# A change to a kernel

A Trainium2 kernel in Tile for eight cores. Each change is traced through the code before it is run; then its result is given, and at the end why.

## The inputs

From the reference program:

~~~python
kernel_name = 'mk_cond_resid_d2_seqx_r4_e79297'
~~~

The reference program's inputs, by name, type and shape, before any split over the cores:

~~~text
x: bfloat16 [128, 64, 256]
cond_2048: bfloat16 [128, 512]
L0_cond_W_in: bfloat16 [1024, 256]
L0_cond_W_conv: bfloat16 [512, 1, 4]
L0_cond_b_conv: bfloat16 [512]
L0_cond_ln_g: bfloat16 [512]
L0_cond_ln_b: bfloat16 [512]
L0_cond_W_xproj: bfloat16 [48, 512]
L0_cond_W_dt: bfloat16 [16, 16]
L0_cond_b_dt: bfloat16 [16]
L0_cond_A_log: bfloat16 [16]
L0_cond_D: bfloat16 [512]
L0_cond_W_out: bfloat16 [256, 512]
L1_cond_q_weight: bfloat16 [256, 256]
L1_cond_k_weight: bfloat16 [256, 256]
L1_cond_v_weight: bfloat16 [256, 256]
L1_cond_w_weight: bfloat16 [256, 256]
L1_cond_u_weight: bfloat16 [256, 256]
~~~

## The kernel

This version passes the check below. Parts that the changes do not touch are left out, as marked.

~~~python
from contextlib import ExitStack
import numpy as np
import concourse.bass as bass
from concourse import mybir
from concourse.act_funcs import IDENTITY_SAT15_5
from concourse.dve_ops import TENSOR_ADD_SAT
F32 = mybir.dt.float32
F16 = mybir.dt.float16
BF = mybir.dt.bfloat16
AF = mybir.ActivationFunctionType
ALU = mybir.AluOpType
AX = mybir.AxisListType
# ... lines 13 to 16 left out
def host_constants():
# ... lines 18 to 21 left out
    mask8 = np.broadcast_to(mask8, (128, 8, 16)).reshape(128, 128)
    selT = (tokt[:, None] == np.arange(16)[None, :]).astype(np.float32)
    mbn = (np.arange(128)[:, None] // 16 == np.arange(8)[None, :]).astype(np.float32)
    nsel = (np.arange(128)[:, None] % 16 == np.arange(16)[None, :]).astype(np.float32)
    par = (np.arange(128) // 16) % 4
    parm = (par[:, None] == np.arange(4)[None, :]).astype(np.float32)
    c32 = np.concatenate([mask8, selT, mbn, nsel, parm], 1).astype(np.float32)
# ... lines 29 to 50 left out
def kernel(tc, ins, outs):
# ... lines 52 to 54 left out
    V, S, T, G, Y = nc.vector, nc.scalar, nc.tensor, nc.gpsimd, nc.sync
# ... lines 56 to 60 left out
    scrX = nc.dram_tensor("x1scr", [16, 64, 256], F16)
    def row(name):
        return ins[name][:].rearrange("(o d) -> o d", o=1)
    es = ExitStack()
    P = es.enter_context(tc.tile_pool(name="persist", bufs=1))
    esS = ExitStack()
    PS = esS.enter_context(tc.tile_pool(name="scanp", bufs=1))
    esA = ExitStack()
    PA = esA.enter_context(tc.tile_pool(name="pha", bufs=1))
    k32 = P.tile([128, 172], F32, name="k32")
    k16 = P.tile([128, 1216], F16, name="k16")
    win = PA.tile([128, 8, 256], BF, name="win")
    wc = PA.tile([128, 4, 4], BF, name="wc")
    wv = ins["L0_cond_W_in"][:, :].rearrange("(c p) i -> p c i", p=128)
    G.dma_start(out=k16[:], in_=d16[:, :])
    Y.dma_start(out=win[:, 0:4], in_=wv[:, 0:4])
    S.dma_start(out=wc[:], in_=ins["L0_cond_W_conv"][:, :, :].rearrange("(c p) o k -> p c (o k)", p=128))
    xt = [[P.tile([128, 256], BF, name=f"xt{s}{k}") for k in range(4)] for s in range(2)]
    def load_x(eng, s, k):
        eng.dma_start(out=xt[s][k][:], in_=x[8 * s:8 * s + 8, 16 * k:16 * k + 16, :].rearrange("b t i -> t b i"))
    load_x(S, 0, 0)
    load_x(Y, 1, 0)
    temb = PA.tile([64, 512], BF, name="temb")
    S.dma_start(out=temb[:], in_=cond[:, :].unsqueeze(0).broadcast_to([4, 16, 512]))
    load_x(Y, 0, 1)
    bconv = PA.tile([128, 512], BF, name="bconv")
    G.dma_start(out=bconv[64:65, :], in_=row("L0_cond_b_conv"))
    load_x(Y, 1, 1)
    wx = PA.tile([48, 512], BF, name="wx")
    wx3 = PA.tile([16, 512], BF, name="wx3")
    wdt = PA.tile([16, 16], BF, name="wdt")
    G.dma_start(out=wx[:], in_=ins["L0_cond_W_xproj"][:, :])
    G.dma_start(out=wx3[:], in_=ins["L0_cond_W_xproj"][32:48, :])
    G.dma_start(out=wdt[:], in_=ins["L0_cond_W_dt"][:, :])
    lng = PA.tile([128, 512], BF, name="lng")
    lnb = PA.tile([128, 512], BF, name="lnb")
    Y.dma_start(out=lng[:], in_=row("L0_cond_ln_g").broadcast_to([128, 512]))
    Y.dma_start(out=lnb[:], in_=row("L0_cond_ln_b").broadcast_to([128, 512]))
    bdtA = PA.tile([128, 2, 16], BF, name="bdtA")
    G.dma_start(out=bdtA[:, 0, :], in_=row("L0_cond_b_dt").broadcast_to([128, 16]))
    G.dma_start(out=bdtA[:, 1, :], in_=row("L0_cond_A_log").broadcast_to([128, 16]))
    G.dma_start(out=k32[:], in_=d32[:, :])
    for k in range(2, 4):
        for s in range(2):
            load_x(Y, s, k)
    Y.dma_start(out=win[:, 4:8], in_=wv[:, 4:8])
    I16 = k16[:, 0:128]
    selt = k16[:, 128:640].rearrange("p (s f c) -> p s f c", s=2, f=2)
    cum = k16[0:4, 640:704]
    oh4 = k16[0:4, 704:1216]
    m8 = k32[:, 0:128].rearrange("p (b n) -> p b n", b=8)
    selT32 = k32[:, 128:144]
    mbn = k32[:, 144:152]
    nsel = k32[:, 152:168]
    parmask = k32[:, 168:172]
    Dcol = PA.tile([128, 4], BF, name="Dcol")
    G.dma_start(out=Dcol[:], in_=ins["L0_cond_D"][:].rearrange("(c p) -> p c", p=128))
    wo = PA.tile([128, 2, 512], BF, name="wo")
    wat = PA.tile([128, 5, 2, 256], BF, name="wat")
    for i, nm in enumerate(("q", "k", "v", "w", "u")):
        Y.dma_start(out=wat[:, i], in_=ins[f"L1_cond_{nm}_weight"][:, :].rearrange("(c p) i -> p c i", p=128))
    s12 = PA.tile([16, 512], BF, name="s12")
    Y.dma_start(out=s12[:], in_=cond[:, :])
    Y.dma_start(out=wo[:], in_=ins["L0_cond_W_out"][:, :].rearrange("(c p) i -> p c i", p=128))
    s1rep = P.tile([128, 2, 256], BF, name="s1rep")
    for s in range(2):
        Y.dma_start(out=s1rep[:, s, :], in_=cond[8 * s:8 * s + 8, 0:256].unsqueeze(0).broadcast_to([16, 8, 256]))
    ohrt = P.tile([128, 2, 512], F16, name="ohrt")
    V.memset(ohrt[:], 0.0)
    Y.dma_start(out=ohrt[0:16], in_=dohr[:, :].rearrange("p (r c) -> p r c", r=2))
    woT = P.tile([128, 4, 256], BF, name="woT")
    waT = P.tile([128, 5, 2, 256], BF, name="waT")
    qs = P.tile([128, 2, 16], F32, name="qs")
    vs = P.tile([128, 2, 16], F32, name="vs")
    wurep = P.tile([128, 8, 512], F16, name="wurep")
    qT = P.tile([128, 2, 2, 8, 64], F16, name="qT")
    km = P.tile([128, 2, 4, 2, 8, 64], F16, name="km")
    vsT = P.tile([128, 2, 2, 8, 64], F16, name="vsT")
    vd = P.tile([128, 16, 272], F16, name="vd")
    x1n = P.tile([128, 8, 256], F16, name="x1n")
    nhalf = P.tile([128, 2], F32, name="nhalf")
    V.memset(nhalf[:], -0.5)
    half = P.tile([128, 2], F32, name="half")
    V.memset(half[:], 0.5)
    zero16 = P.tile([128, 16], F32, name="zero16")
    V.memset(zero16[:], 0.0)
# ... lines 147 to 153 stand in the diff
    xn = [[PS.tile([128, 512], F16, name=f"xn{s}{k}") for k in range(4)] for s in range(2)]
    Sst = [[None] * 4 for s in range(2)]
    Cb = [[PS.tile([128, 16, 8], F16, name=f"Cb{s}{k}") for k in range(4)] for s in range(2)]
    a1T = [PS.tile([128, 16], F32, name=f"a1T{k}") for k in range(4)]
    Pc = [PS.tile([128, 16], F32, name=f"Pc{k}") for k in range(4)]
    iP = [PS.tile([128, 16], F32, name=f"iP{k}") for k in range(4)]
    Lp = [PS.tile([128, 2, 16], F32, name=f"Lp{k}") for k in range(4)]
    yg = [PS.tile([128, 4, 2, 128], F16, name=f"yg{k}") for k in range(4)]
    Irep = PS.tile([128, 128, 16], F16, name="Irep")
    bd = [PS.tile([128, 2, 16], F16, name=f"bd{k}") for k in range(4)]
    xT = PA.tile([128, 2, 2, 536], BF, name="xT")
    V.memset(xT[:, :, :, 0:24], 0.0)
    R = PA.tile([128, 512], F16, name="R")
    V.memset(R[:], 0.0)
    wcT = PA.tile([128, 2, 4, 512], BF, name="wcT")
    wgT = PA.tile([128, 2, 512], BF, name="wgT")
    wxT = PA.tile([128, 4, 48], F16, name="wxT")
    winT = PA.tile([128, 2, 512], BF, name="winT")
    cbc = PA.tile([128, 4, 512], BF, name="cbc")
# ... lines 173 to 178 stand in the diff
    for c in range(4):
        T.transpose(pw[:, c * 128:(c + 1) * 128], wc[:, c, :], Ibf[:])
    wcT4 = wk.tile([4, 512], F16, name="wcT4", bufs=1)
    V.tensor_copy(wcT4[:], pw[:])
    for lag in range(4):
        pb = ps.tile([128, 512], F32, name="xc")
        T.matmul(pb[:], lhsT=oh4[:, (3 - lag) * 128:(4 - lag) * 128], rhs=wcT4[:], start=True, stop=True)
        S.copy(cbc[:, lag, :], pb[:])
    pt = ps.tile([128, 2, 512], BF, name="tp", bufs=2)
    for c in range(4):
        for kc in range(2):
            T.transpose(pt[:, kc, c * 128:(c + 1) * 128], win[:, c, kc * 128:(kc + 1) * 128], Ibf[:])
    V.tensor_copy(winT[:], pt[:])
    for lag in range(4):
        V.tensor_tensor(out=wcT[:, :, lag, :], in0=winT[:], in1=cbc[:, lag:lag + 1, :].broadcast_to([128, 2, 512]), op=ALU.mult)
    def prep_x(k):
        for s in range(2):
            pt = ps.tile([128, 2, 128], BF, name="tp", bufs=2)
            for kc in range(2):
                T.transpose(pt[:, kc, :], xt[s][k][:, kc * 128:(kc + 1) * 128], Ibf[:])
            S.copy(xT[:, :, s, 24 + 128 * k:152 + 128 * k], pt[:])
    prep_x(0)
    pc = ps.tile([64, 512], F32, name="pp", bufs=1)
# ... lines 202 to 208 stand in the diff
            T.transpose(px[:, c, :], wx[:, c * 128:(c + 1) * 128], Ibf[0:48, 0:48])
        V.tensor_copy(wxT[:, :, 0:32], px[:, :, 0:32])
        pd = ps.tile([16, 16], BF, name="sm", bufs=1)
        T.transpose(pd[:], wdt[:], Ibf[0:16, 0:16])
        wdtT = wk.tile([16, 16], BF, name="wdtT", bufs=1)
        V.tensor_copy(wdtT[:], pd[:])
        pd2 = ps.tile([128, 4, 16], F32, name="sm", bufs=1)
        for c in range(4):
            T.matmul(pd2[:, c, :], lhsT=wx3[:, c * 128:(c + 1) * 128], rhs=wdtT[:], start=True, stop=True)
        V.tensor_copy(wxT[:, :, 32:48], pd2[:])
        pt = ps.tile([128, 2, 512], BF, name="tp", bufs=2)
        for c in range(4):
# ... lines 221 to 236 stand in the diff
            first = True
            for lag in range(4):
                for kc in range(2):
                    o = (16 * k + 3 - lag) * 8
                    T.matmul(xc[:], lhsT=xT[:, kc, s, o:o + 128], rhs=wcT[:, kc, lag, :], start=first, stop=False)
                    first = False
# ... lines 243 to 284 stand in the diff
        for s in range(2):
# ... lines 286 to 321 stand in the diff
            for q in range(nch):
                r = slice(q * w, (q + 1) * w)
                eng.tensor_tensor(out=sv[:, r], in0=Irep[:, r], in1=bd[k][:, s, :].unsqueeze(1).broadcast_to([128, w, 16]), op=ALU.mult)
    def gates(s):
        for c in range(4):
            pg = ps.tile([128, 512], F32, name="xc")
            for kc in range(2):
# ... lines 329 to 346 stand in the diff
            T.transpose(pt[:, d, c * 128:(c + 1) * 128], wo[:, c, d * 128:(d + 1) * 128], Ibf[:])
    S.copy(woT[:], pt[:])
    wsq = wk.tile([128, 5, 512], BF, name="wsq", bufs=1)
    for i in range(5):
        pt = ps.tile([128, 2, 256], BF, name="tp", bufs=2)
        for c in range(2):
            for kc in range(2):
                T.transpose(pt[:, kc, c * 128:(c + 1) * 128], wat[:, i, c, kc * 128:(kc + 1) * 128], Ibf[:])
        S.copy(waT[:, i], pt[:])
        wf = waT[:, i].rearrange("p k o -> p (k o)")
        V.tensor_tensor(out=wsq[:, i], in0=wf, in1=wf, op=ALU.mult)
    psq = ps.tile([128, 4, 16], BF, name="tp", bufs=2)
    for c in range(4):
        T.transpose(psq[:, c, :], s12[:, c * 128:(c + 1) * 128], Ibf[0:16, 0:16])
    sT = wk.tile([128, 4, 16], F32, name="sT", bufs=1)
    S.copy(sT[:], psq[:])
    sq = wk.tile([128, 4, 16], BF, name="sq", bufs=1)
    V.tensor_tensor(out=sq[:], in0=sT[:], in1=sT[:], op=ALU.mult)
    pdc = ps.tile([128, 5, 2, 16], F32, name="tp", bufs=2)
    for i in range(5):
        for oc in range(2):
            for kc in range(2):
                T.matmul(pdc[:, i, oc, :], lhsT=wsq[:, i, kc * 256 + oc * 128:kc * 256 + oc * 128 + 128],
# ... lines 370 to 379 stand in the diff
    V.scalar_tensor_tensor(out=qf, in0=dc[:, 0, :], scalar=0.25, in1=dc[:, 1, :], op0=ALU.mult, op1=ALU.mult)
    V.tensor_tensor(out=vf, in0=dc[:, 2, :], in1=sT[:, 2:4, :].rearrange("p a b -> p (a b)"), op=ALU.mult)
    dcw = wk.tile([128, 4, 16], F16, name="dcw", bufs=1)
    V.tensor_copy(dcw[:], dc[:, 3:5, :].rearrange("p a (b c) -> p (a b) c", b=2))
    pwu = ps.tile([16, 4, 128], F16, name="tp", bufs=2)
    for j in range(4):
        T.transpose(pwu[:, j, :], dcw[:, j, :], I16)
    wu16 = wk.tile([16, 512], F16, name="wu16", bufs=1)
    V.tensor_copy(wu16[:], pwu[:].rearrange("p a b -> p (a b)"))
    Y.dma_start(out=scr[:, :], in_=wu16[:])
    sc4 = scr[:, :].rearrange("(p two) i -> two p i", two=2)
    for h in range(2):
# ... lines 392 to 521 stand in the diff
                    T.matmul(pv[64 * l:64 * l + 64, b], lhsT=xlT[:, kc, s, 4 * g + b, :], rhs=wvl[kc][:, :, l, :],
                             start=(kc == 0), stop=(kc == 1), skip_group_check=True, tile_position=(0, 64 * l))
# ... lines 524 to 549 stand in the diff
    obuf = [PO.tile([128, 256], BF, name=f"obuf{p}") for p in range(8)]
    every = [PO.tile([128, 8, 256], BF, name=f"every{p}") for p in range(8)]
    cc = es.enter_context(tc.collective(replica_groups=[list(range(8))], shared_outs=[e[:] for e in every], sems=8))
# ... lines 553 to 562 stand in the diff
                for r in range(2):
# ... lines 564 to 588 stand in the diff
                T.matmul(po[64 * b2:64 * b2 + 64, j], lhsT=pT[:, j, 64 * b2:64 * b2 + 64], rhs=vd[:, 2 * p + b2, j * 34:j * 34 + 34],
                         start=True, stop=True, skip_group_check=True, tile_position=(0, 64 * b2))
        rc = wb.tile([128, 8, 2], F32, name="rc")
# ... lines 592 to 606 stand in the diff
        for oc in range(2):
# ... lines 608 to 629 stand in the diff
~~~

## The check

Each version is built for the chip and then run in the instruction-level simulator with its race detector on. The run must end, and the outputs must be finite and agree with the reference within bounds. A version can fail by a data race, a semaphore race, a deadlock, NaN or inf, wrong values, a read of memory that it has not written, or a refusal by the build. The simulator fills memory that was never written with NaN and refuses most reads of bytes that still belong to an earlier tile. Tile gives a tile its slot at its first write; tiles of one tag take their slots in the order in which the code first writes them, while other ready work may be reordered; a deadlock over slots is found when the kernel is built.

## Change 1, to the kernel above

~~~diff
--- before.py
+++ after.py
@@ -147,7 +147,7 @@
     xlT = P.tile([128, 2, 2, 8, 64], F16, name="xlT")
     mTs = [P.tile([128, 128], F16, name=f"mT{i}") for i in range(2)]
     for m in mTs:
-        V.memset(m[:], 0.0)
+        G.memset(m[:], 0.0)
     gT = PS.tile([128, 4, 2, 512], F16, name="gT")
     xnT = PS.tile([128, 4, 2, 512], F16, name="xnT")
     diagD = PS.tile([128, 4, 128], F16, name="diagD")
@@ -173,6 +173,7 @@
     psA_es = ExitStack()
     ps = psA_es.enter_context(tc.tile_pool(name="psA", bufs=4, space=PSUM))
     wk = esA.enter_context(tc.tile_pool(name="wkA", bufs=3))
+    man = es.enter_context(tc.manual_schedule(engines={mybir.EngineType.PE, mybir.EngineType.Activation, mybir.EngineType.DVE}))
     Ibf = P.tile([128, 128], BF, name="Ibf")
     V.tensor_copy(Ibf[:], I16)
     pw = ps.tile([4, 512], BF, name="sm", bufs=1)
@@ -202,7 +203,6 @@
     T.matmul(pc[:], lhsT=cum, rhs=wcT4[:], start=True, stop=True)
     V.tensor_tensor(out=R[0:64, :], in0=pc[:], in1=temb[:], op=ALU.mult)
     V.tensor_copy(R[64:65, :], bconv[64:65, :])
-    prep_x(1)
     def prep_misc():
         px = ps.tile([128, 4, 48], BF, name="sm", bufs=1)
         for c in range(4):
@@ -221,16 +221,8 @@
             for kc in range(2):
                 T.transpose(pt[:, kc, c * 128:(c + 1) * 128], win[:, 4 + c, kc * 128:(kc + 1) * 128], Ibf[:])
         S.copy(wgT[:], pt[:])
-    negA = PA.tile([128, 16], F32, name="negA")
-    S.activation(negA[:], bdtA[:, 1, :], AF.Tanh)
-    V.tensor_scalar(out=negA[:], in0=negA[:], scalar1=-0.01, scalar2=None, op0=ALU.mult)
-    G.tensor_copy(Irep[:], I16.unsqueeze(2).broadcast_to([128, 128, 16]))
-    Dc32 = wk.tile([128, 4], F32, name="Dc32", bufs=1)
-    G.tensor_copy(Dc32[:], Dcol[:])
-    mvs, rss, xss, pps = {}, {}, {}, {}
+    mvs, rss, xss, pps, sss, sts = {}, {}, {}, {}, {}, {}
     def conv(k):
-        mv = mvs[k] = wk.tile([128, 2, 2], F32, name="mv")
-        rs = rss[k] = wk.tile([128, 2], F32, name="rs")
         xss[k] = []
         for s in range(2):
             xc = ps.tile([128, 512], F32, name="xc")
@@ -243,42 +235,56 @@
             T.matmul(xc[:], lhsT=selt[:, s, min(k, 1), :], rhs=R[:], start=False, stop=True)
             xs = wk.tile([128, 512], F16, name="xs", bufs=6)
             S.activation(xs[:], xc[:], AF.Silu)
+            xss[k].append(xs)
+    def bn(k):
+        mv = mvs[k] = wk.tile([128, 2, 2], F32, name="mv")
+        rs = rss[k] = wk.tile([128, 2], F32, name="rs")
+        for s in range(2):
             st = wk.tile([128, 6], F32, name="st")
-            V.bn_stats(st[:], xs[:])
+            V.bn_stats(st[:], xss[k][s][:])
             V.bn_aggr(mv[:, s, :], st[:])
-            xss[k].append(xs)
         ve = wk.tile([128, 2], F32, name="ve")
         V.tensor_scalar(out=ve[:], in0=mv[:, :, 1], scalar1=1e-5, scalar2=None, op0=ALU.add)
         G.tensor_tensor(out=rs[:], in0=ve[:], in1=nhalf[:], op=ALU.pow)
-    def normalize(k):
+    def nrm(k):
         mv, rs = mvs[k], rss[k]
-        ss = wk.tile([128, 2], F32, name="ss")
-        pp = ps.tile([128, 2, 48], F32, name="pp", bufs=1)
-        for s in range(2):
-            xq = xn[s][k]
+        for s in range(2):
             xh = wk.tile([128, 512], F16, name="xh", bufs=3)
             V.tensor_scalar(out=xh[:], in0=xss[k][s][:], scalar1=mv[:, s, 0:1], scalar2=rs[:, s:s + 1], op0=ALU.subtract, op1=ALU.mult)
-            (V if k == 0 else G).tensor_tensor(out=xh[:], in0=xh[:], in1=lng[:], op=ALU.mult)
-            V.tensor_tensor(out=xq[:], in0=xh[:], in1=lnb[:], op=ALU.add)
+            V.tensor_tensor(out=xh[:], in0=xh[:], in1=lng[:], op=ALU.mult)
+            V.tensor_tensor(out=xn[s][k][:], in0=xh[:], in1=lnb[:], op=ALU.add)
+    def sqr(k):
+        ss = sss[k] = wk.tile([128, 2], F32, name="ss")
+        for s in range(2):
             junk = wk.tile([128, 512], F16, name="junk", bufs=2)
-            S.activation(junk[:], xq[:], AF.Square, accum_out=ss[:, s:s + 1])
+            S.activation(junk[:], xn[s][k][:], AF.Square, accum_out=ss[:, s:s + 1])
+    def tr(k):
+        for s in range(2):
             ptx = ps.tile([128, 4, 128], F16, name="tp", bufs=2)
             for c in range(4):
-                T.transpose(ptx[:, c, :], xq[:, c * 128:(c + 1) * 128], I16)
+                T.transpose(ptx[:, c, :], xn[s][k][:, c * 128:(c + 1) * 128], I16)
             S.copy(xnT[:, :, s, k * 128:(k + 1) * 128], ptx[:])
+    def xp(k):
+        pp = ps.tile([128, 2, 48], F32, name="pp", bufs=1)
+        for s in range(2):
             for c in range(4):
                 T.matmul(pp[:, s, :], lhsT=xnT[:, c, s, k * 128:(k + 1) * 128], rhs=wxT[:, c, :], start=(c == 0), stop=(c == 3))
         nm = wk.tile([128, 2], F32, name="nm")
-        V.tensor_scalar(out=nm[:], in0=ss[:], scalar1=1.0, scalar2=None, op0=ALU.min)
+        V.tensor_scalar(out=nm[:], in0=sss[k][:], scalar1=1.0, scalar2=None, op0=ALU.min)
         G.tensor_tensor(out=nm[:], in0=nm[:], in1=half[:], op=ALU.pow)
         pc = wk.tile([128, 2, 48], F32, name="pc")
         V.tensor_copy(pc[:], pp[:])
         a = wk.tile([128, 2, 16], F32, name="a")
         V.tensor_tensor(out=a[:], in0=pc[:, :, 32:48], in1=bdtA[:, 0:1, :].broadcast_to([128, 2, 16]), op=ALU.add)
         S.activation(a[:], a[:], AF.Tanh)
-        pps[k] = (pc, nm, a)
-    def coefs(k):
-        pp, nm, a = pps[k]
+        Ecs = []
+        for s in range(2):
+            Ec = wk.tile([128, 8, 16], F16, name="Ec", bufs=4)
+            V.tensor_tensor(out=Ec[:], in0=pc[:, s, 16:32].unsqueeze(1).broadcast_to([128, 8, 16]), in1=m8, op=ALU.mult)
+            Ecs.append(Ec)
+        pps[k] = (pc, nm, a, Ecs)
+    def c1(k):
+        pp, nm, a, Ecs = pps[k]
         V.tensor_tensor(out=a[:], in0=a[:], in1=negA[:].unsqueeze(1).broadcast_to([128, 2, 16]), op=ALU.mult)
         V.tensor_scalar(out=a[:], in0=a[:], scalar1=1.0, scalar2=None, op0=ALU.add)
         pa = ps.tile([128, 2, 16], F32, name="sm", bufs=1)
@@ -286,36 +292,36 @@
             Ea = wk.tile([128, 8, 16], F32, name="Ea")
             V.tensor_tensor(out=Ea[:], in0=m8, in1=a[:, s, :].unsqueeze(1).broadcast_to([128, 8, 16]), op=ALU.mult)
             T.matmul(pa[:, s, :], lhsT=Ea[:].rearrange("p b n -> p (b n)"), rhs=selT32, start=True, stop=True)
-        V.tensor_copy(a1T[k][:], pa[:, 1, :])
-        V.tensor_tensor_scan(out=Pc[k][:], data0=pa[:, 0, :], data1=zero16[:], initial=(1.0 if k == 0 else Pc[k - 1][:, 15:16]),
-                             op0=ALU.mult, op1=ALU.add)
-        V.reciprocal(iP[k][:], Pc[k][:])
-        V.tensor_scalar(out=Lp[k][:, 0, :], in0=iP[k][:], scalar1=10.0, scalar2=None, op0=ALU.mult)
-        V.tensor_scalar(out=Lp[k][:, 1, :], in0=iP[k][:], scalar1=-10.0, scalar2=None, op0=ALU.mult)
-        Fi = wk.tile([128, 16, 8], F32, name="Fi")
-        V.tensor_tensor(out=Fi[:], in0=iP[k][:].unsqueeze(2).broadcast_to([128, 16, 8]), in1=mbn.unsqueeze(1).broadcast_to([128, 16, 8]), op=ALU.mult)
-        pit = ps.tile([128, 16], F32, name="sm", bufs=1)
-        T.matmul(pit[:], lhsT=Fi[:].rearrange("p t b -> p (t b)"), rhs=nsel, start=True, stop=True)
+        sts[k] = pa
+        pcbs = []
+        for s in range(2):
+            pcb = ps.tile([128, 16, 8], F16, name="tp", bufs=2)
+            T.transpose(pcb[:].rearrange("p t b -> p (t b)"), Ecs[s][:].rearrange("p b n -> p (b n)"), I16)
+            pcbs.append(pcb)
         bd32 = wk.tile([128, 2, 16], F32, name="bd32")
         V.tensor_tensor(out=bd32[:], in0=pp[:, :, 0:16], in1=nm[:].unsqueeze(2).broadcast_to([128, 2, 16]), op=ALU.mult)
         ra = wk.tile([128, 16], F32, name="ra")
         V.reciprocal(ra[:], a[:, 1, :])
         V.scalar_tensor_tensor(out=bd[k][:, 1, :], in0=bd32[:, 1, :], scalar=1.55, in1=ra[:], op0=ALU.mult, op1=ALU.mult)
+        V.tensor_scalar(out=Cb[1][k][:], in0=pcbs[1][:], scalar1=1.0 / 1.55, scalar2=None, op0=ALU.mult)
+        V.tensor_copy(a1T[k][:], pa[:, 1, :])
+        V.tensor_tensor_scan(out=Pc[k][:], data0=pa[:, 0, :], data1=zero16[:], initial=(1.0 if k == 0 else Pc[k - 1][:, 15:16]),
+                             op0=ALU.mult, op1=ALU.add)
+        V.reciprocal(iP[k][:], Pc[k][:])
+        Fi = wk.tile([128, 16, 8], F32, name="Fi")
+        V.tensor_tensor(out=Fi[:], in0=iP[k][:].unsqueeze(2).broadcast_to([128, 16, 8]), in1=mbn.unsqueeze(1).broadcast_to([128, 16, 8]), op=ALU.mult)
+        V.tensor_scalar(out=Lp[k][:, 0, :], in0=iP[k][:], scalar1=10.0, scalar2=None, op0=ALU.mult)
+        V.tensor_scalar(out=Lp[k][:, 1, :], in0=iP[k][:], scalar1=-10.0, scalar2=None, op0=ALU.mult)
+        V.tensor_tensor(out=Cb[0][k][:], in0=pcbs[0][:], in1=Pc[k][:].unsqueeze(2).broadcast_to([128, 16, 8]), op=ALU.mult)
+        sts[k] = (Fi, bd32)
+    def c2(k):
+        Fi, bd32 = sts[k]
+        pit = ps.tile([128, 16], F32, name="sm", bufs=1)
+        T.matmul(pit[:], lhsT=Fi[:].rearrange("p t b -> p (t b)"), rhs=nsel, start=True, stop=True)
         V.tensor_tensor(out=bd[k][:, 0, :], in0=bd32[:, 0, :], in1=pit[:], op=ALU.mult)
-        if k < 2:
-            build(k, V)
-        for s in range(2):
-            Ec = wk.tile([128, 8, 16], F16, name="Ec")
-            V.tensor_tensor(out=Ec[:], in0=pp[:, s, 16:32].unsqueeze(1).broadcast_to([128, 8, 16]), in1=m8, op=ALU.mult)
-            pcb = ps.tile([128, 16, 8], F16, name="tp", bufs=2)
-            T.transpose(pcb[:].rearrange("p t b -> p (t b)"), Ec[:].rearrange("p b n -> p (b n)"), I16)
-            if s == 0:
-                V.tensor_tensor(out=Cb[s][k][:], in0=pcb[:], in1=Pc[k][:].unsqueeze(2).broadcast_to([128, 16, 8]), op=ALU.mult)
-            else:
-                V.tensor_scalar(out=Cb[s][k][:], in0=pcb[:], scalar1=1.0 / 1.55, scalar2=None, op0=ALU.mult)
     def build(k, eng):
         for s in (1, 0):
-            Sst[s][k] = PS.tile([128, 16, 128], F16, name=f"S{s}", bufs=2)
+            Sst[s][k] = PS.tile([128, 16, 128], F16, name=f"S{s}", bufs=4)
             sv = Sst[s][k][:].rearrange("p t (b n) -> p (t b) n", n=16)
             nch = 4 if eng is G else 1
             w = 128 // nch
@@ -329,18 +335,46 @@
                 T.matmul(pg[:], lhsT=wgT[:, kc, c * 128:(c + 1) * 128], rhs=xT[:, kc, s, 24:536], start=(kc == 0), stop=(kc == 1))
             S.activation(gT[:, c, s, :], pg[:], AF.Silu)
     conv(0)
+    prep_x(1)
     prep_misc()
-    normalize(0)
+    negA = PA.tile([128, 16], F32, name="negA")
+    S.activation(negA[:], bdtA[:, 1, :], AF.Tanh)
+    V.tensor_scalar(out=negA[:], in0=negA[:], scalar1=-0.01, scalar2=None, op0=ALU.mult)
+    G.tensor_copy(Irep[:], I16.unsqueeze(2).broadcast_to([128, 128, 16]))
+    Dc32 = wk.tile([128, 4], F32, name="Dc32", bufs=1)
+    G.tensor_copy(Dc32[:], Dcol[:])
+    conv(1)
+    bn(0)
+    nrm(0)
     prep_x(2)
-    conv(1)
-    coefs(0)
+    bn(1)
+    tr(0)
+    sqr(0)
+    conv(2)
+    nrm(1)
+    xp(0)
     prep_x(3)
-    normalize(1)
-    conv(2)
-    coefs(1)
-    normalize(2)
+    tr(1)
+    sqr(1)
+    c1(0)
     conv(3)
-    coefs(2)
+    bn(2)
+    nrm(2)
+    c2(0)
+    xp(1)
+    gates(0)
+    tr(2)
+    bn(3)
+    sqr(2)
+    c1(1)
+    gates(1)
+    nrm(3)
+    build(0, V)
+    c2(1)
+    xp(2)
+    tr(3)
+    sqr(3)
+    c1(2)
     pt = ps.tile([128, 4, 256], BF, name="tp", bufs=2)
     for c in range(2):
         for d in range(4):
@@ -370,10 +404,11 @@
                          rhs=sq[:, (0 if i < 3 else 2) + kc, :], start=(kc == 0), stop=(kc == 1))
     dc = wk.tile([128, 5, 32], F32, name="dc", bufs=1)
     V.tensor_scalar(out=dc[:], in0=pdc[:].rearrange("p a b c -> p a (b c)"), scalar1=1e-8, scalar2=None, op0=ALU.add)
-    gates(0)
-    normalize(3)
-    gates(1)
-    coefs(3)
+    build(1, V)
+    c2(2)
+    xp(3)
+    c1(3)
+    c2(3)
     S.activation(dc[:], dc[:], AF.Sqrt)
     V.reciprocal(dc[:], dc[:])
     qf, vf = qs[:].rearrange("p a b -> p (a b)"), vs[:].rearrange("p a b -> p (a b)")
@@ -392,130 +427,179 @@
         Y.dma_start(out=wurep[64 * h:64 * h + 64], in_=sc4[h:h + 1].broadcast_to([64, 8, 512]))
     for c in range(4):
         V.tensor_scalar(out=diagD[:, c], in0=I16, scalar1=Dc32[:, c:c + 1], scalar2=None, op0=ALU.mult)
-    G.memset(vd[:], 0.0)
     vd5 = vd[:].rearrange("p b (j l d) -> p b j l d", l=2, d=17)
-    for l in range(2):
-        G.memset(vd5[64 * l:64 * l + 64, :, :, l, 16:17], 1.0)
     psA_es.close()
     psS_es = ExitStack()
     ps = psS_es.enter_context(tc.tile_pool(name="psS", bufs=2, space=PSUM, reuse_waits="tile"))
     esA.close()
     wkS = esS.enter_context(tc.tile_pool(name="wkS", bufs=2, reuse_waits="tile"))
-    st_ = {"g": None, "w": [None, None], "y": None}
-    def scan(k):
-        for tt in range(16):
-            t = 16 * k + tt
-            cs = slice(tt * 8, tt * 8 + 8)
-            v0 = ps.tile([128, 512], F32, name="v0")
+    zt, vt, gs, ws, ys = {}, {}, {}, {}, {}
+    pend = []
+    def p_v(t):
+        if t < 64:
+            k, tt = divmod(t, 16)
+            v0 = vt[t] = ps.tile([128, 512], F32, name="v0", bufs=2)
             T.matmul(v0[:], lhsT=Sst[0][k][:, tt, :], rhs=xn[0][k][:], start=True, stop=True)
-            g = wkS.tile([128, 512], F16, name="g", bufs=6)
-            l1, l0 = Lp[k][:, 0, tt:tt + 1], Lp[k][:, 1, tt:tt + 1]
-            if t == 0:
-                V.tensor_scalar(out=g[:], in0=v0[:], scalar1=l1, scalar2=l0, op0=ALU.min, op1=ALU.max)
-            else:
-                V.custom_op(TENSOR_ADD_SAT, out=g[:], in0=st_["g"][:], in1=v0[:], s0=l1, s1=l0)
-            st_["g"] = g
-            ws = []
-            for hf in range(2):
-                z1 = ps.tile([128, 256], F32, name="z", bufs=3)
-                T.matmul(z1[:], lhsT=Sst[1][k][:, tt, :], rhs=xn[1][k][:, hf * 256:(hf + 1) * 256], start=True, stop=(t == 0))
-                if t:
-                    T.matmul(z1[:], lhsT=I16, rhs=st_["w"][hf][:], start=False, stop=True)
-                w = wkS.tile([128, 256], F16, name=f"w{hf}", bufs=6)
-                S.activation(w[:], z1[:], IDENTITY_SAT15_5, scale=a1T[k][:, tt:tt + 1])
-                ws.append(w)
-            st_["w"] = ws
-            if t:
-                emit_y(*st_["py"])
-            st_["py"] = (k, tt, g, ws)
-            yield
-    def emit_y(k, tt, g, ws):
+    def p_z(t, hf):
+        if t < 64:
+            k, tt = divmod(t, 16)
+            z = zt[t, hf] = ps.tile([128, 256], F32, name="z", bufs=3)
+            T.matmul(z[:], lhsT=Sst[1][k][:, tt, :], rhs=xn[1][k][:, hf * 256:(hf + 1) * 256], start=True, stop=(t == 0))
+    def p_w(t, hf):
+        k, tt = divmod(t, 16)
+        z = zt.pop((t, hf))
+        if t:
+            T.matmul(z[:], lhsT=I16, rhs=ws[t - 1, hf][:], start=False, stop=True)
+        w = ws[t, hf] = wkS.tile([128, 256], F16, name=f"w{hf}", bufs=5)
+        S.activation(w[:], z[:], IDENTITY_SAT15_5, scale=a1T[k][:, tt:tt + 1])
+    def p_g(t):
+        k, tt = divmod(t, 16)
+        v0 = vt.pop(t)
+        g = gs[t] = wkS.tile([128, 512], F16, name="g", bufs=5)
+        l1, l0 = Lp[k][:, 0, tt:tt + 1], Lp[k][:, 1, tt:tt + 1]
+        if t == 0:
+            V.tensor_scalar(out=g[:], in0=v0[:], scalar1=l1, scalar2=l0, op0=ALU.min, op1=ALU.max)
+        else:
+            V.custom_op(TENSOR_ADD_SAT, out=g[:], in0=gs[t - 1][:], in1=v0[:], s0=l1, s1=l0)
+    def p_y(t):
+        k, tt = divmod(t, 16)
         if tt % 8 == 0:
-            y = st_["y"] = ps.tile([128, 4, 2, 64], F32, name="y", bufs=1)
+            y = ys[0] = ps.tile([128, 4, 2, 64], F32, name="y", bufs=2)
             for c in range(4):
                 T.matmul(y[:, c], lhsT=diagD[:, c, :], rhs=xnT[:, c, :, k * 128 + tt * 8:k * 128 + tt * 8 + 64],
                          start=(c == 0), stop=False, skip_group_check=True)
-        y = st_["y"]
+        y = ys[0]
         q8 = (tt % 8) * 8
         for s in range(2):
             for c in range(4):
-                src = g[:, c * 128:(c + 1) * 128] if s == 0 else ws[c // 2][:, (c % 2) * 128:(c % 2) * 128 + 128]
+                src = gs[t][:, c * 128:(c + 1) * 128] if s == 0 else ws[t, c // 2][:, (c % 2) * 128:(c % 2) * 128 + 128]
                 T.matmul(y[:, c, s, q8:q8 + 8], lhsT=src, rhs=Cb[s][k][:, tt, :],
                          start=False, stop=(tt % 8 == 7), skip_group_check=True)
         if tt % 8 == 7:
+            pend.append((k, tt, y))
+    def p_yg():
+        if pend:
+            k, tt, y = pend.pop()
             o = (tt - 7) * 8
             V.tensor_tensor(out=yg[k][:, :, :, o:o + 64], in0=y[:], in1=gT[:, :, :, k * 128 + o:k * 128 + o + 64], op=ALU.mult)
-    spare = [("wk", 2), ("v0", 2), ("z", 3), ("y", 1), ("wk", 2), ("v0", 2), ("z", 3), ("z", 3)]
-    turn = [0]
-    def scratch(k, shape, dt):
-        if k < 3:
-            return ps.tile(shape, dt, name="wk", bufs=2)
-        turn[0] += 1
-        nm, nb = spare[turn[0] % 8]
-        return ps.tile(shape, dt, name=nm, bufs=nb)
-    def pre_attn(k):
-        tw = slice(16 * k, 16 * k + 16)
-        mv = wkS.tile([128, 2, 2], F32, name="mv")
-        rs = wkS.tile([128, 2], F32, name="rs")
-        xms = []
-        E = G if k < 3 else V
-        for s in range(2):
-            px = scratch(k, [128, 256], F32)
+    wvl = [waT[:, 2, kc, :].rearrange("p (j l d) -> p j l d", l=2, d=16) for kc in range(2)]
+    class Pre:
+        def __init__(self, k):
+            self.k, self.tw = k, slice(16 * k, 16 * k + 16)
+            self.mv = wkS.tile([128, 2, 2], F32, name="mv")
+            self.rs = wkS.tile([128, 2], F32, name="rs")
+            self.px, self.x1, self.xm, self.xl, self.pt, self.pq = {}, {}, {}, {}, {}, {}
+            self.bank = ("wk", 1)
+        def scratch(self, shape, dt):
+            return ps.tile(shape, dt, name=self.bank[0], bufs=self.bank[1])
+        def wout(self, s):
+            px = self.px[s] = self.scratch([128, 256], F32)
             for c in range(4):
-                T.matmul(px[:], lhsT=yg[k][:, c, s, :], rhs=woT[:, c, :], start=(c == 0), stop=(c == 3))
-            x1 = wkS.tile([128, 256], F16, name="x1", bufs=3)
-            V.tensor_tensor(out=x1[:], in0=px[:], in1=xt[s][k][:], op=ALU.add)
-            Y.dma_start(out=scrX[8 * s:8 * s + 8, tw, :].rearrange("b t i -> t b i"), in_=x1[:])
-            xm = wkS.tile([128, 256], F16, name="xm", bufs=3)
-            E.tensor_tensor(out=xm[:], in0=x1[:], in1=s1rep[:, s, :], op=ALU.mult)
-            yield
+                T.matmul(px[:], lhsT=yg[self.k][:, c, s, :], rhs=woT[:, c, :], start=(c == 0), stop=(c == 3))
+        def resid(self, s):
+            x1 = self.x1[s] = wkS.tile([128, 256], F16, name="x1", bufs=3)
+            V.tensor_tensor(out=x1[:], in0=self.px[s][:], in1=xt[s][self.k][:], op=ALU.add)
+            Y.dma_start(out=scrX[8 * s:8 * s + 8, self.tw, :].rearrange("b t i -> t b i"), in_=x1[:])
+            xm = self.xm[s] = wkS.tile([128, 256], F16, name="xm", bufs=3)
+            V.tensor_tensor(out=xm[:], in0=x1[:], in1=s1rep[:, s, :], op=ALU.mult)
+        def stats(self, s):
+            mv, rs = self.mv, self.rs
             st = wkS.tile([128, 6], F32, name="st")
-            V.bn_stats(st[:], xm[:])
+            V.bn_stats(st[:], self.xm[s][:])
             V.bn_aggr(mv[:, s, :], st[:])
             V.tensor_scalar(out=rs[:, s:s + 1], in0=mv[:, s, 1:2], scalar1=1e-5, scalar2=None, op0=ALU.add)
             G.tensor_tensor(out=rs[:, s:s + 1], in0=rs[:, s:s + 1], in1=nhalf[:, 0:1], op=ALU.pow)
-            xms.append(xm)
-            yield
-        def proj(i, s):
-            pq = scratch(k, [128, 2, 128], F32)
+        def norm(self, s):
+            xl = self.xl[s] = wkS.tile([128, 256], F16, name="xl")
+            V.tensor_scalar(out=xl[:], in0=self.xm[s][:], scalar1=self.mv[:, s, 0:1], scalar2=self.rs[:, s:s + 1], op0=ALU.subtract, op1=ALU.mult)
+        def trans(self, s):
+            pt = self.pt[s] = self.scratch([128, 2, 128], F16)
+            for kc in range(2):
+                T.transpose(pt[:, kc, :], self.xl[s][:, kc * 128:(kc + 1) * 128], I16)
+        def copyT(self, s, eng=None):
+            for kc in range(2):
+                o, i = xlT[:, kc, s, :, self.tw].rearrange("p b t -> p t b"), self.pt[s][:, kc, :].rearrange("p (t b) -> p t b", b=8)
+                (S.copy if eng is None else eng.tensor_copy)(o, i)
+        def proj(self, i, s):
+            pq = self.scratch([128, 2, 128], F32)
             for oc in range(2):
                 for kc in range(2):
-                    T.matmul(pq[:, oc, :], lhsT=waT[:, i, kc, oc * 128:oc * 128 + 128], rhs=xlT[:, kc, s, :, tw], start=(kc == 0), stop=(kc == 1))
-            return pq[:].rearrange("p o (b t) -> p o b t", t=16)
-        def dst(buf, s):
-            return buf[:, :, s, :, tw]
-        def bc(v, s):
-            return v[:, :, 8 * s:8 * s + 8].unsqueeze(3).broadcast_to([128, 2, 8, 16])
-        for s in range(2):
-            xl = wkS.tile([128, 256], F16, name="xl")
-            V.tensor_scalar(out=xl[:], in0=xms[s][:], scalar1=mv[:, s, 0:1], scalar2=rs[:, s:s + 1], op0=ALU.subtract, op1=ALU.mult)
-            pt = scratch(k, [128, 2, 128], F16)
-            for kc in range(2):
-                T.transpose(pt[:, kc, :], xl[:, kc * 128:(kc + 1) * 128], I16)
-            for kc in range(2):
-                (V.tensor_copy if k == 3 and kc else S.copy)(xlT[:, kc, s, :, tw].rearrange("p b t -> p t b"), pt[:, kc, :].rearrange("p (t b) -> p t b", b=8))
-            yield
-            V.tensor_tensor(out=dst(qT, s), in0=proj(0, s), in1=bc(qs, s), op=ALU.mult)
-            yield
-            pk = proj(1, s)
-            if k < 3:
-                kk = wkS.tile([128, 2, 8, 16], F16, name="kk", bufs=2)
-                S.copy(kk[:], pk)
-                for pr in range(4):
-                    G.tensor_scalar(out=km[:, :, pr, s, :, tw], in0=kk[:], scalar1=parmask[:, pr:pr + 1], scalar2=None, op0=ALU.mult)
-            else:
-                for pr in range(4):
-                    if pr < 2:
-                        S.activation(km[:, :, pr, s, :, tw], pk, AF.Copy, scale=parmask[:, pr:pr + 1])
-                    else:
-                        V.tensor_scalar(out=km[:, :, pr, s, :, tw], in0=pk, scalar1=parmask[:, pr:pr + 1], scalar2=None, op0=ALU.mult)
-            yield
-        for s in range(2):
-            V.tensor_tensor(out=dst(vsT, s), in0=proj(2, s), in1=bc(vs, s), op=ALU.mult)
-            yield
-    wvl = [waT[:, 2, kc, :].rearrange("p (j l d) -> p j l d", l=2, d=16) for kc in range(2)]
-    def values(s, g):
-        pv = scratch(3, [128, 4, 8, 16], F32)
+                    T.matmul(pq[:, oc, :], lhsT=waT[:, i, kc, oc * 128:oc * 128 + 128], rhs=xlT[:, kc, s, :, self.tw], start=(kc == 0), stop=(kc == 1))
+            self.pq[i, s] = pq[:].rearrange("p o (b t) -> p o b t", t=16)
+        def dst(self, buf, s):
+            return buf[:, :, s, :, self.tw]
+        def scaled(self, buf, i, v, s):
+            V.tensor_tensor(out=self.dst(buf, s), in0=self.pq[i, s], in1=v[:, :, 8 * s:8 * s + 8].unsqueeze(3).broadcast_to([128, 2, 8, 16]), op=ALU.mult)
+        def keys(self, s):
+            kk = wkS.tile([128, 2, 8, 16], F16, name="kk", bufs=2)
+            S.copy(kk[:], self.pq[1, s])
+            for pr in range(4):
+                G.tensor_scalar(out=km[:, :, pr, s, :, self.tw], in0=kk[:], scalar1=parmask[:, pr:pr + 1], scalar2=None, op0=ALU.mult)
+        def keys_fast(self, s):
+            for pr in range(4):
+                if pr % 2:
+                    S.activation(km[:, :, pr, s, :, self.tw], self.pq[1, s], AF.Copy, scale=parmask[:, pr:pr + 1])
+                else:
+                    V.tensor_scalar(out=km[:, :, pr, s, :, self.tw], in0=self.pq[1, s], scalar1=parmask[:, pr:pr + 1], scalar2=None, op0=ALU.mult)
+        def background(self):
+            n = None
+            a, b = 0, 1
+            return [
+                (lambda: self.wout(a), n, n),
+                (lambda: self.wout(b), lambda: self.resid(a), n),
+                (n, lambda: self.resid(b), n),
+                (n, lambda: self.stats(a), n),
+                (n, lambda: self.stats(b), n),
+                (n, n, n),
+                (n, lambda: self.norm(a), n),
+                (lambda: self.trans(a), lambda: self.norm(b), n),
+                (lambda: self.trans(b), n, lambda: self.copyT(a)),
+                (lambda: self.proj(0, a), n, lambda: self.copyT(b)),
+                (lambda: self.proj(1, a), lambda: self.scaled(qT, 0, qs, a), n),
+                (lambda: self.proj(0, b), n, lambda: self.keys(a)),
+                (lambda: self.proj(1, b), lambda: self.scaled(qT, 0, qs, b), n),
+                (lambda: self.proj(2, a), n, lambda: self.keys(b)),
+                (lambda: self.proj(2, b), lambda: self.scaled(vsT, 2, vs, a), n),
+                (n, lambda: self.scaled(vsT, 2, vs, b), n),
+            ]
+    build(2, G)
+    build(3, G)
+    G.memset(vd[:], 0.0)
+    for l in range(2):
+        G.memset(vd5[64 * l:64 * l + 64, :, :, l, 16:17], 1.0)
+    def run(f):
+        if f is not None:
+            f()
+    p_v(0)
+    p_z(0, 0)
+    p_z(0, 1)
+    bg = None
+    for t in range(64):
+        k, tt = divmod(t, 16)
+        if tt == 1 and k:
+            bg = Pre(k - 1).background()
+        pe_f, dve_f, act_f = bg[(tt - 1) % 16] if bg else (None, None, None)
+        p_w(t, 0)
+        p_v(t + 1)
+        run(act_f)
+        p_w(t, 1)
+        p_z(t + 1, 0)
+        run(dve_f)
+        p_yg()
+        p_g(t)
+        if t:
+            p_y(t - 1)
+        p_z(t + 1, 1)
+        run(pe_f)
+        if tt == 0:
+            bg = None
+    p_y(63)
+    dum = wkS.tile([128, 1], F32, name="dum", bufs=1)
+    S.activation(dum[:], ws[63, 1][:, 0:1], AF.Exp)
+    p_yg()
+    def values(s, g, bank):
+        pre.bank = bank
+        pv = pre.scratch([128, 4, 8, 16], F32)
         for b in range(4):
             for l in range(2):
                 for kc in range(2):
@@ -524,26 +608,44 @@
         o = 8 * s + 4 * g
         for l in range(2):
             r = slice(64 * l, 64 * l + 64)
-            (S.copy if l else V.tensor_copy)(vd5[r, o:o + 4, :, l, 0:16], pv[r])
-    for k in range(4):
-        if k in (1, 2):
-            build(k + 1, G)
-        bg = pre_attn(k - 1) if k else iter(())
-        for i, _ in enumerate(scan(k)):
-            if i:
-                next(bg, None)
-        for _ in bg:
-            pass
-    emit_y(*st_["py"])
-    dum = wkS.tile([128, 1], F32, name="dum", bufs=1)
-    S.activation(dum[:], st_["w"][1][:, 0:1], AF.Exp)
-    for _ in pre_attn(3):
-        pass
+            (S.copy if l or s else V.tensor_copy)(vd5[r, o:o + 4, :, l, 0:16], pv[r])
+    pre = Pre(3)
+    V2, Z3, Y2, W1 = ("v0", 2), ("z", 3), ("y", 2), ("wk", 1)
     for s in range(2):
-        for g in range(2):
-            values(s, g)
+        pre.bank = V2
+        pre.wout(s)
+        pre.resid(s)
+        pre.stats(s)
+    pre.bank = Z3
+    for s in range(2):
+        pre.norm(s)
+        pre.trans(s)
+    pre.copyT(0)
+    pre.copyT(1, V)
+    pre.proj(0, 0)
+    pre.scaled(qT, 0, qs, 0)
+    pre.bank = Y2
+    pre.proj(1, 0)
+    pre.keys_fast(0)
+    pre.proj(0, 1)
+    pre.bank = W1
+    pre.proj(1, 1)
+    pre.scaled(qT, 0, qs, 1)
+    pre.keys_fast(1)
+    values(0, 0, Z3)
+    values(0, 1, Z3)
     for p in range(8):
         Y.dma_start(out=x1n[:, p, :], in_=scrX[2 * p:2 * p + 2, :, :].rearrange("b t c -> (b t) c"))
+    def late_a():
+        pre.bank = Y2
+        for s in range(2):
+            pre.proj(2, s)
+            pre.scaled(vsT, 2, vs, s)
+    def late_b():
+        values(1, 0, Z3)
+        values(1, 1, W1)
+    late_a()
+    late_b()
     psS_es.close()
     esS.close()
     PO = es.enter_context(tc.tile_pool(name="outp", bufs=1, reuse_waits="tile"))
@@ -553,10 +655,12 @@
     ps = es.enter_context(tc.tile_pool(name="psB", bufs=1, space=PSUM, reuse_waits="tile"))
     wb = es.enter_context(tc.tile_pool(name="wkB", bufs=2, reuse_waits="tile"))
     ov = out[:, :, :].rearrange("b t i -> (b t) i").rearrange("(r p q) c -> p q r c", r=8, p=8)
-    pes, ons, pos = {}, {}, {}
-    def att1(p):
+    pes, ons, scs, pms, pts, pots = {}, {}, {}, {}, {}, {}
+    def a_s(p):
+        if p > 7:
+            return
         s, bb = p // 4, 2 * (p % 4)
-        sc = ps.tile([128, 2, 512], F32, name="sc", bufs=2)
+        sc = scs[p] = ps.tile([128, 2, 512], F32, name="sc", bufs=2)
         scv = sc[:].rearrange("p r (o h k) -> p r o h k", o=2, h=4)
         for oc in range(2):
             for b2 in range(2):
@@ -564,25 +668,39 @@
                     T.matmul(scv[64 * b2:64 * b2 + 64, r, oc], lhsT=qT[64 * r:64 * r + 64, oc, s, bb + b2, :],
                              rhs=km[64 * r:64 * r + 64, oc, :, s, bb + b2, :], start=(oc == 0), stop=False,
                              skip_group_check=True, tile_position=(64 * r, 64 * b2))
-        mx = wb.tile([128, 16], F16, name="mx")
+        mx = pms[p] = wb.tile([128, 16], F16, name="mx")
         V.reduce_max(mx[:].rearrange("p (r c) -> p r c", r=2), sc[:].rearrange("p r (c k) -> p r c k", k=64), axis=AX.X)
-        pm = ps.tile([16, 128], F16, name="pm")
+    def a_pm(p):
+        if p > 7:
+            return
+        mx = pms[p]
+        pm = pms[p] = ps.tile([16, 128], F16, name="pm")
         T.transpose(pm[:], mx[:], I16)
-        mT = mTs[p % 2]
-        S.mul(mT[0:16, :], pm[:], -1.0)
-        for r in range(2):
-            T.matmul(sc[:, r, :], lhsT=mT[:], rhs=ohrt[:, r, :], start=False, stop=True, skip_group_check=True)
-        pe = pes[p] = wb.tile([128, 2, 2, 2, 128], F16, name="pe")
-        S.activation(pe[:].rearrange("p r o h c -> p r (o h c)"), sc[:], AF.Exp)
-    def att2(p):
+    def a_mt(p):
+        if p < 8:
+            S.mul(mTs[p % 2][0:16, :], pms[p][:], -1.0)
+    def a_sub(p):
+        if p < 8:
+            for r in range(2):
+                T.matmul(scs[p][:, r, :], lhsT=mTs[p % 2][:], rhs=ohrt[:, r, :], start=False, stop=True, skip_group_check=True)
+    def a_exp(p):
+        if p < 8:
+            pe = pes[p] = wb.tile([128, 2, 2, 2, 128], F16, name="pe")
+            S.activation(pe[:].rearrange("p r o h c -> p r (o h c)"), scs[p][:], AF.Exp)
+    def a_pt(p):
         pe = pes[p]
         ppt = ps.tile([128, 8, 128], F16, name="tp")
         for oc in range(2):
             for r in range(2):
                 for h in range(2):
                     T.transpose(ppt[:, oc * 4 + r * 2 + h, :], pe[:, r, oc, h, :], I16)
+        pts[p] = ppt
+    def a_ptc(p):
         pT = wb.tile([128, 8, 128], F16, name="pT")
-        S.copy(pT[:], ppt[:])
+        S.copy(pT[:], pts[p][:])
+        pts[p] = pT
+    def a_av(p):
+        pT = pts[p]
         po = ps.tile([128, 8, 2, 17], F32, name="po")
         for j in range(8):
             for b2 in range(2):
@@ -592,15 +710,21 @@
         V.reciprocal(rc[:], po[:, :, :, 16])
         on = ons[p] = wb.tile([128, 8, 2, 16], F16, name="on")
         V.tensor_tensor(out=on[:], in0=po[:, :, :, 0:16], in1=rc[:].unsqueeze(3).broadcast_to([128, 8, 2, 16]), op=ALU.mult)
-    def att3(p):
-        s, bb = p // 4, 2 * (p % 4)
+    def a_pot(p):
+        if p < 0:
+            return
         pot = ps.tile([128, 2, 128], F16, name="mm")
         onf = ons[p][:].rearrange("p j l d -> p (j l d)")
         for oc in range(2):
             T.transpose(pot[:, oc, :], onf[:, oc * 128:(oc + 1) * 128], I16)
-        oT = wb.tile([128, 2, 128], F16, name="oT")
+        oT = pots[p] = wb.tile([128, 2, 128], F16, name="oT")
         V.tensor_tensor(out=oT[:].rearrange("p o (b t) -> p o b t", b=2), in0=pot[:].rearrange("p o (b t) -> p o b t", b=2),
                         in1=vs[:, :, 2 * p:2 * p + 2].unsqueeze(3).broadcast_to([128, 2, 2, 64]), op=ALU.mult)
+    def a_pf(p):
+        if p < 0:
+            return
+        s, bb = p // 4, 2 * (p % 4)
+        oT = pots[p]
         pf = ps.tile([128, 2, 256], F32, name="mm")
         for oc in range(2):
             T.matmul(pf[:, 1, :], lhsT=vsT[:, oc, s, bb:bb + 2, :].rearrange("p b t -> p (b t)"), rhs=waT[:, 4, oc, :], start=(oc == 0), stop=(oc == 1))
@@ -608,22 +732,32 @@
             T.matmul(pf[:, 0, :], lhsT=oT[:, oc, :], rhs=waT[:, 3, oc, :], start=(oc == 0), stop=(oc == 1))
         fo = wb.tile([128, 2, 256], F16, name="fo")
         V.tensor_tensor(out=fo[:], in0=pf[:], in1=wurep[:, p, :].rearrange("p (a o) -> p a o", a=2), op=ALU.mult)
-        E = V if p == 7 else G
         f2 = wb.tile([128, 256], F16, name="f2")
-        E.tensor_tensor(out=f2[:], in0=fo[:, 0, :], in1=x1n[:, p, :], op=ALU.add)
-        E.tensor_tensor(out=obuf[p][:], in0=f2[:], in1=fo[:, 1, :], op=ALU.add)
+        V.tensor_tensor(out=f2[:], in0=fo[:, 0, :], in1=x1n[:, p, :], op=ALU.add)
+        V.tensor_tensor(out=obuf[p][:], in0=f2[:], in1=fo[:, 1, :], op=ALU.add)
+        send(p)
     def send(p):
         inc = cc.remote_dma_broadcast_einops(every[p][:], obuf[p][:], remote_sem=cc.sems[p], repeat="R p f -> S p R f")
         cc.wait_inc(cc.sems[p], inc, acquire=[every[p][:]])
         Y.dma_start(out=ov[p], in_=every[p][:])
-    att1(0)
-    for p in range(8):
-        if p < 7:
-            att1(p + 1)
-        att2(p)
-        if p:
-            att3(p - 1)
-            send(p - 1)
-    att3(7)
-    send(7)
+    a_s(0)
+    a_s(1)
+    a_pm(0)
+    a_mt(0)
+    a_sub(0)
+    a_exp(0)
+    a_pm(1)
+    for i in range(8):
+        a_pt(i)
+        a_mt(i + 1)
+        a_sub(i + 1)
+        a_ptc(i)
+        a_pot(i - 1)
+        a_s(i + 2)
+        a_pf(i - 1)
+        a_av(i)
+        a_pm(i + 2)
+        a_exp(i + 1)
+    a_pot(7)
+    a_pf(7)
     es.close()
~~~

### Trace

1. Diff in order.
 - `mTs` memset moves from V to G.
 - `tc.manual_schedule` is entered for PE, Activation and DVE.
 - `prep_x(1)`, `negA`, `Irep` and `Dc32` move later.
 - `conv`/`normalize`/`coefs` split into `conv, bn, nrm, sqr, tr, xp, c1, c2`; PSUM tags xc, tp, pp, sm; `Ec` bufs 3 to 4; `S0`/`S1` bufs 2 to 4.
 - New call order for phase A.
 - The `vd` memsets move after `esA.close()`.
 - The scan becomes `p_v, p_z, p_w, p_g, p_y, p_yg`; tags v0 2, z 3, y 2, wk 1.
 - `pre_attn` becomes class `Pre` with a 16-entry `background()` list.
 - The tail becomes `Pre(3)` calls, `late_a`, `late_b`.
 - Attention splits into `a_s` through `a_pf`; `send(p)` moves into `a_pf`.

2. `G.memset(m[:], 0.0)`: fp16 SBUF, legal on GpSimd. `S.mul(mTs[p % 2][0:16, :], ...)` and the `a_sub` matmul both come later and Tile tracks the dependency. Closed.

3. With a fixed order on PE, ACT and DVE, can a slot cycle arise in phase A? That needs a tile whose first write precedes, in the code, the last reader of the tile it replaces. `sm` (1): `pa` in `c1(k)` is last read by the scan in the same call, `pit` in `c2(k)` by `bd[k][:, 0, :]`, and the calls run c1(0), c2(0), c1(1), c2(1), c1(2), c2(2), c1(3), c2(3). `tp` (2): the two `pcb` tiles are both read inside `c1`. `pp` (1): copied to `pc` inside `xp`. `xs` (6): conv(3) replaces conv(0)'s tiles after bn(0) and nrm(0). `Ec` (4): xp(2) reuses xp(0)'s tiles after c1(0). `ss`, `pc`, `a`, `mv` with 3: the k=3 tile replaces k=0, whose readers have gone by. No cycle.

4. Are inputs written before the moved reads? conv(0) reads `xT` columns 0 to 151: zeros plus `prep_x(0)`. conv(1) reads up to 279; `prep_x(1)` wrote 152 to 279 before it. `prep_x(2)` precedes conv(2), `prep_x(3)` conv(3) and gates. `negA` is written before c1(0). build(0,V) follows c2(0), build(1,V) follows c2(1). Closed by those lines.

5. SBUF: `S0`/`S1` add 4 × 4096 = 16384 bytes. persist: k32 704, k16 2432, xt 4096, s1rep 1024, ohrt 2048, woT 2048, waT 5120, qs/vs 256, wurep 8192, qT 4096, km 16384, vsT 4096, vd 8704, x1n 4096, small 128, xlT 4096, mT 512, Ibf 256 = 68288. scanp: gT, xnT, xn, yg 8192 each, S 32768, Irep 4096, Cb 2048, diagD 1024, a1T/Pc/iP 768, Lp 512, bd 512 = 74496. pha: about 40736. wkA: about 26432. Sum about 209952. The Trainium skill's SBUF page gives about 208 KiB usable, 212992 bytes. About 3040 bytes remain.

6. PSUM: psA 4 + 2 + 1 + 1 = 8 banks; psS v0 2 + z 3 + y 2 + wk 1 = 8; psB sc 2×2, then pm, tp, po, mm = 8. Eight exist.

7. Scan slots. Trip t=1: `p_w(1,0)` reads z(1,0); `p_v(2)` takes v0's slot from t=0, read by `p_g(0)`; `p_z(2,0)` takes a z slot read in trip 0; `p_z(2,1)` takes z(1,0)'s slot, already read. At t=63 `p_v(64)` and `p_z(64, ..)` are guarded by `t < 64`. `g` and `w` have 5 slots and are read only one trip later. `y` (2) is read by `p_yg` one trip after its last matmul. No cycle.

8. `wk` has one slot. Each background entry runs act_f, dve_f, pe_f within a trip: `resid(a)` before `wout(b)`, `copyT(a)` before `trans(b)`, `keys(a)` before `proj(0, b)`, `scaled(vsT, 2, vs, a)` before `proj(2, b)`. Each old reader is ahead of the new writer. `wout(a)` at t=17 reads `yg[0]`, completed by the `p_yg()` of that same trip, earlier in the code. Closed.

9. Does every background entry run? `bg[(tt - 1) % 16]` with `if tt == 1 and k: bg = Pre(k - 1).background()`. Entries counted: 0 wout(a), 1 wout(b), 2 resid(b), 3 and 4 stats, 5 empty, 6 norm(a), 7 trans(a), 8 trans(b), 9 proj(0,a), 10 proj(1,a), 11 proj(0,b), 12 proj(1,b), 13 proj(2,a), 14 proj(2,b) with scaled(vsT,a), 15 scaled(vsT,b).
 Pre(0): entry 0 at t=17, entry 14 at t=31, entry 15 at t=32, where tt=0 gives (-1) % 16 = 15; then `bg = None`. Pre(1): t=33 to t=48. Pre(2): t=49 is entry 0, t=63 is entry 14, and entry 15 would need t=64. `range(64)` stops at 63.

10. Is entry 15 of Pre(2) run after the loop? The following lines are `p_y(63)`, `dum`, the Exp activation, `p_yg()`, then the definition of `values` and `pre = Pre(3)`. `late_a` calls `pre.scaled(vsT, 2, vs, s)` on Pre(3), whose `tw` is 48 to 63. Nothing touches `bg` again. So `vsT[:, :, 1, :, 32:48]` has no writer: the allocation `vsT = P.tile(...)` shows no memset, and `scaled` is its only printed writer. The result of `proj(2, 1)` for k=2 is left in its `wk` tile unread.

11. Who reads it? `a_pf(p)` uses `vsT[:, oc, s, bb:bb + 2, :]` as `lhsT` with `s = p // 4`. For p=4, s=1, bb=0 and all 64 tokens, columns 32 to 47 of both batches are unwritten. `persist` is the first pool entered, stays open and holds one buffer per tile, so those bytes belong to no earlier tile and hold the NaN fill. `pf[:, 1, :]` gets NaN in those token rows; `fo`, `obuf[4]` and the broadcast carry it to `out`. p=0 to 3 use s=0, fully written by entry 14.

12. Remaining places. `sc` (2): `a_s(i+2)` replaces `scs[i]`, whose `a_exp(i)` ran the trip before. `pm` (1): `a_pm(i+2)` follows `a_mt(i+1)`. `pts[p]` is transposed and copied before the next `tp`. `mm` alternates `pot` and `pf`, each read before the next. `vd` columns 0 to 15 are written by `values` for all s and g, after the G memsets. No earlier failure shows.

13. Weighing: the missing trip is certain on every schedule. Slot cycles and space close, the latter by about 3 KB. The unwritten `vsT` slice reaches a matmul as NaN fill rather than as another tile's bytes, so the forecast is NaN from p=4 onward; a report naming the unwritten read itself is the nearby alternative.

Verdict before the run: it produces NaN or inf (chance of passing: 4 in 100).

### Result

The version read memory that it had not written, or went out of bounds.

~~~text
concourse.bass_interp.WorkerFailure: Worker process crashed during simulation: 1 (exit code 1), 2 (exit code 1), 3 (exit code 1), 4 (exit code 1), 5 (exit code 1), 6 (exit code 1), 7 (exit code 1), 8 (exit code 1)
Worker 1 raised RuntimeError: Attempt to read data for sbuf tensor vsT_170 (id: 39) accessed memory that's partially uninitialized
(The other workers' errors are in this exception's `raised`, and on stderr.)
~~~

## Trying a fix

Steps 9 to 11 found this. The partially uninitialized vsT_170 is `vsT`; its missing part is `vsT[:, :, 1, :, 32:48]`, Pre(2)'s entry 15. All eight workers run this code. `bg` survives the loop, so one call there supplies the write before Pre(3) reuses `wk`.

~~~diff
--- before.py
+++ after.py
@@ -594,4 +594,5 @@
         if tt == 0:
             bg = None
+    run(bg[15][1])
     p_y(63)
     dum = wkS.tile([128, 1], F32, name="dum", bufs=1)
~~~

After t=63 `bg` still holds Pre(2)'s list, and entry 15 has only a DVE part. Its input, `proj(2, b)`, was issued in that trip, and its `wk` slot is next taken by Pre(3)'s `proj(1, 1)`, later in the code. No tile is added, so space stands. The remaining risk is a second fault in the reordered attention or the sends, which the first run may have stopped before reaching. Chance of passing: 85 in 100.

The patched version passed the check.

The run confirms that the missing call was the only fault that this check sees; the patched version was not run on a chip. The patch cures it: the slice is now computed from `proj(2, 1)` before attention reads it. It gives up none of the change and adds one DVE operation at the end of the scan. Handling entry 15 at t=63 after that trip's `run(pe_f)` would also do.

## Why change 1 failed

The deciding rule comes from the check: a matmul's read of SBUF that the version has not written fails, and the read itself is refused, before any value is computed from it.

Before the change, `for _ in bg: pass` drained the generator at the end of every block, so any step that the trips of the scan had not reached would still have run; here its 12 yields already fitted within the block's 15 `next` calls. The indexed list has 16 entries, one more than the 15 trips with `tt` from 1 to 15, and no such drain.

On a chip the outputs would most likely be wrong too (not run): by the code, the matmul reads bytes that no instruction of the kernel wrote.

The trace in hindsight. The cause was right, but the manner of failure was misjudged. Steps 9 and 10 decided it: entry 15 of Pre(2) "would need t=64".

False statements: step 11, "`pf[:, 1, :]` gets NaN", and step 13, "the forecast is NaN from p=4 onward"; the simulator refused the read of `vsT` itself, the alternative that step 13 only mentioned. Step 5, "bd 512": four tiles of 2 × 16 fp16 are 256 bytes, so scanp is 74240 rather than 74496, the total 209696, and about 3,100 bytes remain rather than "about 3040". Step 11, "fully written by entry 14": for s=0 entry 14 writes only tokens 0 to 47, and `late_a` writes 48 to 63.

Step 10 rests on printed lines, some left out. The patched version settles the doubts over space, slots and banks for the simulator.

To carry over. When a generator that was drained after its loop becomes a fixed list indexed by the trip number, run the last block by hand and check that an entry which spills into the next block's first trip still has one. Where an unwritten slice is then read by a matmul, expect this checker to refuse the read before any NaN reaches an output.
